# A change to a kernel

A Trainium2 kernel in raw Bass. Each change is traced through the code before it is run; then its result is given, and at the end why.

## The inputs

The reference program's inputs, by name, type and shape:

~~~text
L0_attn_x: float32 [4, 1024, 128]
L0_attn_log_A_diag: float32 [128, 16]
L0_attn_B_w: float32 [16, 128]
L0_attn_C_w: float32 [128, 16]
L0_attn_D_vec: float32 [128]
L0_ffn_ln1_w: float32 [128]
L0_ffn_ln1_b: float32 [128]
L0_ffn_ln2_w: float32 [128]
L0_ffn_ln2_b: float32 [128]
L0_ffn_conv_w: float32 [128, 1, 3]
L0_ffn_attn_w: float32 [128, 384]
L0_ffn_proj_w: float32 [128, 128]
L0_ffn_router_w: float32 [128, 4]
L0_ffn_expert_wv: float32 [4, 128, 1024]
L0_ffn_expert_proj: float32 [4, 512, 128]
~~~

## The kernel

This version passes the check below. Parts that the changes do not touch are left out, as marked.

~~~python
from contextlib import ExitStack
import numpy as np
import concourse.bass as bass
# ... lines 4 to 9 stand in the diff
P = 128
NB = 4
T = 1024
D = 128
S = 16
CH = 8
G = D * S // P
NH = 16
HD = 8
HG = 4
KT = T // P
NE = 4
# ... lines 22 to 27 stand in the diff
VC = 9
VW = 32
C_IDENT, C_MASKQ, C_MASKK = 0, P, 2 * P
C_COS, C_SIN = 3 * P, 3 * P + T
C_DS = C_SIN + T
C_DD = C_DS + S
# ... lines 34 to 40 stand in the diff
    c[:, C_IDENT:C_IDENT + P] = np.eye(P)
    c[:, C_MASKQ:C_MASKQ + P] = np.where(n[None, :] > n[:, None], MASKED, 0.0)
    c[:, C_MASKK:C_MASKK + P] = np.where(n[:, None] > n[None, :], MASKED, 0.0)
    inv = (1.0 / 10000.0 ** (np.arange(0, HD, 2, dtype=np.float32) / HD)).astype(np.float32)
# ... lines 45 to 48 left out
    c[:, C_DS:C_DS + S] = (n % S)[:, None] == np.arange(S)[None, :]
    c[:, C_DD:C_DD + 8] = (n // S)[:, None] == np.arange(8)[None, :]
    j = n // S
    r = np.arange(CH)
# ... lines 53 to 58 stand in the diff
        self.eng, self.sem, self.base, self.n = eng, sem, 0, 0
    def done(self, ins):
        ins.then_inc(self.sem, 1)
        self.n += 1
    def sync(self):
        self.eng.wait_ge(self.sem, self.base + self.n)
    def link(self, ins):
        self.done(ins)
        self.sync()
# ... lines 68 to 86 left out
def place(n, heads, i):
    at = heads.index(i)
    per = 4 if n == 128 else 2 if n == 256 else 1
    return at // per, (at % per) * n
def layer_kernel(nc, const, x, log_a, b_w, c_w, d_vec, ln1_w, ln1_b, ln2_w, ln2_b, conv_w,
                 attn_w, proj_w, router_w, expert_wv, expert_proj, out):
    ctx = ExitStack()
    with ctx:
        def sb(name, shape, dt=F32):
            return ctx.enter_context(nc.sbuf_tensor(name, shape, dt))
        def sem(name):
# ... lines 98 to 103 stand in the diff
        mask_k = sb("mask_k", [P, P], BF16)
        w_qkv = sb("w_qkv", [P, 3 * D])
        w_rot = sb("w_rot", [P, 2 * D])
        w_proj = sb("w_proj", [P, D])
        w_router = sb("w_router", [P, NE])
        vecs = sb("vecs", [P, 8])
        x1 = sb("x1", [P, NB, CH, D])
        v_all = sb("v_all", [P, NB, KT, NH, VC])
        o_all = sb("o_all", [P, NB, KT, D])
        eps_t = sb("eps_t", [P, 1])
        ones = sb("ones", [32, P])
        zero3 = sb("zero3", [3, T], BF16)
        region = nc.sbuf_base + 64 - nc.sbuf_base % 64
        class Region:
# ... lines 118 to 124 stand in the diff
                return t
        ra = Region()
        cos = ra("cos", [P, T])
        sin = ra("sin", [P, T])
# ... lines 129 to 164 left out
        rb = Region()
# ... lines 166 to 169 left out
        oT = [rb(f"oT{n}", [P, 512]) for n in range(2)]
        mx = [rb(f"mx{n}", [P, 4, KT]) for n in range(2)]
        mxb = [rb(f"mxb{n}", [P, 4, 4]) for n in range(2)]
        m_neg = rb("m_neg", [32, P])
# ... lines 174 to 190 stand in the diff
        scc = [rc(f"scc{u}", [P, 4, CH]) for u in range(2)]
# ... lines 192 to 202 stand in the diff
        s_weights = sem("weights_loaded")
        s_experts = sem("experts_loaded")
        s_set_act = sem("setup_act")
        s_set_dve = sem("setup_dve")
# ... lines 207 to 252 left out
        s_on = sem("half_normalised")
# ... lines 254 to 258 left out
        s_acc = [sem(f"acc_started{u}") for u in range(2)]
        s_varc = [sem(f"variance2_ready{u}") for u in range(2)]
        s_sdc = [sem(f"deviation2_ready{u}") for u in range(2)]
        s_zz = [sem(f"zz_ready{u}") for u in range(2)]
        s_zt = [sem(f"zz_transposed{u}") for u in range(2)]
# ... lines 264 to 287 stand in the diff
                (cst[:, :], const[:, 0:C_COS]), (small[:, :], const[:, C_DS:C_ALL]),
                (lg_d[:, :], log_a), (cw_d[:, :], c_w),
                (lg_g[:, :], log_a.rearrange("(g e) s -> g (e s)", e=8)),
                (cw_g[:, :], c_w.rearrange("(g e) s -> g (e s)", e=8)),
                (bw_s[:, :], b_w), (dv[:, :], d_vec.rearrange("(d o) -> d o", o=1)),
            ):
                sp.dma_start(dst, src).then_inc(s_params, 16)
            for u in range(2):
                sp.dma_start(xt[u][:, :, :], x_v[u]).then_inc(s_x[u], 16)
            for dst, src in (
# ... lines 298 to 303 left out
                (vecs[:, 3:4], ln2_b.rearrange("(d o) -> d o", o=1)),
                (vecs[:, 4:7], conv_w.rearrange("c o k -> c (o k)")),
            ):
                sp.dma_start(dst, src).then_inc(s_weights, 16)
            for u in range(2):
                sp.wait_ge(s_xtr[u], 1)
                sp.dma_start(xt[u][:, :, :], x_v[2 + u]).then_inc(s_x[u], 16)
            with sp.Fori(0, 2) as i:
                for k, dram in ((0, q_parts), (1, k_parts)):
                    for u in range(2):
                        for j, s, credit in ((0, s_cast1, 0), (1, s_cast2, 0), (2, s_cast3, CAST3_CREDIT)):
                            sp.wait_ge(s[k], 2 * i + u + 1 + credit)
                            dst = dram[2 * i + u].rearrange("h j d t -> j h d t")[j]
                            sp.dma_start(dst, part[k][j][:, :]
                                         ).then_inc(s_stored[k], 16)
            for k in range(2):
                sp.wait_ge(s_stored[k], 16 * 3 * NB + STORED_CREDIT)
            sp.wait_ge(s_clear, 2)
            def stage(b, g):
                q_g = q_parts[b].rearrange("h j d t -> (j d) h t")[:, 4 * g:4 * g + 4, :]
                k_g = k_parts[b].rearrange("h j d t -> (j d) h t")[:, 4 * g:4 * g + 4, :]
                for i in range(3):
                    sp.dma_start(qs[g][24 * i:24 * i + 24, :, :], q_g).then_inc(s_stage[g], 16)
                    for j in range(3):
                        at = 24 * i + 8 * j
                        sp.dma_start(ks[g][at:at + 8, :, :], k_g[8 * i:8 * i + 8]).then_inc(s_stage[g], 16)
                sp.dma_start(qs[g][96:99, :, :], zero3[:, :].unsqueeze(1).broadcast_to([3, 4, T])
                             ).then_inc(s_stage[g], 16)
            def max_rows(n, g):
                sp.wait_ge(s_mp, n + 1)
                for j in range(3):
                    sp.dma_start(qs[g][96 + j:97 + j, :, :], m_part[j][:, :]).then_inc(s_mrow, 16)
            for g in range(HG):
# ... lines 337 to 344 stand in the diff
                    max_rows(g - 1, g - 1)
                if g >= 2:
                    sp.wait_ge(s_es, NEU * (g - 1))
                    stage(1, g - 2)
            with sp.Fori(1, NB - 1) as b:
                for g in range(HG):
                    max_rows(4 * b + g - 1, (g + 3) % 4)
                    sp.wait_ge(s_es, NEU * (4 * b + g - 1))
                    stage(b + 1 if g >= 2 else b, (g + 2) % 4)
            for g in range(HG):
                n = 4 * (NB - 1) + g
                max_rows(n - 1, (g + 3) % 4)
                if g < 2:
# ... lines 358 to 363 stand in the diff
                    sp.dma_start(out_v[2 * i + u], zz[u][:, :, :]).then_inc(s_out[u], 16)
            for u in range(2):
                sp.wait_ge(s_out[u], 32 + OUT_CREDIT)
        @block.tensor
        def _(pe):
            mm = nc.tensor.matmul
            def tp(out_, in_, k=P):
                return nc.tensor.transpose(out_, in_, ident[0:k, 0:k])
            pe.sem_inc(s_mr, MR_CREDIT)
            pe.sem_inc(s_ex, EX_CREDIT)
            for u in range(2):
# ... lines 375 to 382 stand in the diff
            tp(ps[:, 1, 0:P], a_rep[:, :, :].rearrange("d j s -> d (j s)"))
            tp(ps[:, 1, P:2 * P], c_rep[:, :, :].rearrange("d j s -> d (j s)"))
            tp(ps[:, 2, 0:G], lg_g[:, :], G)
            tp(ps[:, 2, G:2 * G], cw_g[:, :], G).then_inc(s_set_pe, 1)
# ... lines 387 to 452 left out
            def max_unit(n, b, g, idx):
# ... lines 454 to 457 left out
                pe.wait_ge(s_mr, NMU * n + idx - 1 + MR_CREDIT)
# ... lines 459 to 469 left out
            def exp_unit(n, g, idx):
# ... lines 471 to 474 left out
                pe.wait_ge(s_ex, NEU * n + idx - 1 + EX_CREDIT)
                diag = q0 == P * j
                for h in heads:
                    bank, col = place(nq, heads, h)
                    first = col == 0
# ... lines 480 to 488 left out
            def weigh(n, par, idx):
# ... lines 490 to 494 left out
                pe.wait_ge(s_ex, NEU * n + idx + 1 + EX_CREDIT)
# ... lines 496 to 500 left out
            def turn_max(n, par):
                pe.wait_ge(s_mg, n + 1)
                tp(ps[0:32, MISC, 0:P], mx[par][:, :, :].rearrange("p h t -> p (h t)")).then_inc(s_mt, 1)
# ... lines 504 to 508 left out
            def step(mn, mb, mg, en, eg, first_exp=False, last_exp=False):
# ... lines 510 to 516 left out
                for k in range(NEU):
# ... lines 518 to 521 left out
                    if k == 2 and not first_exp:
                        pe.wait_ge(s_on, 2 * en - 1)
                        turn_out(en - 1, 1)
                    if k == 5:
                        if not first_exp:
                            pe.wait_ge(s_on, 2 * en)
# ... lines 528 to 552 left out
            step(None, None, None, 4 * NB - 2, 2)
            step(None, None, None, 4 * NB - 1, 3, last_exp=True)
            pe.wait_ge(s_on, 2 * 4 * NB - 1)
            turn_out(4 * NB - 1, 1)
# ... lines 557 to 564 stand in the diff
                        last = tp(ps[:, 4 * u + t // 4, (t % 4) * P:(t % 4 + 1) * P], o_in[u][:, t, :])
                    last.then_inc(s_otr[u], 1)
                for u in range(2):
                    pe.wait_ge(s_oca[u], i + 1)
                    for r in range(CH):
                        last = mm(ps[:, 4 * u + 2 + r // 4, (r % 4) * P:(r % 4 + 1) * P],
                                  ocT[u][:, :, r], w_proj[:, :], start=(r % 4 == 0), stop=True,
                                  skip_group_check=True)
                    last.then_inc(s_pj[u], 1)
                for u in range(2):
                    pe.wait_ge(s_zz[u], i + 1)
# ... lines 576 to 578 left out
                for u in range(2):
                    pe.wait_ge(s_h2[u], i + 1)
                    for r in range(CH):
                        last = mm(ps[:, 4 * u + 2, r * NE:(r + 1) * NE], h2T[u][:, r, :], w_router[:, :],
# ... lines 583 to 615 stand in the diff
            for k in range(2):
                act.sem_inc(s_stored[k], STORED_CREDIT)
            act.sem_inc(s_pv, PV_CREDIT)
            act.sem_inc(s_ot, OT_CREDIT)
            act.wait_ge(s_params, 16 * 8)
            A(lg_d[:, :], lg_d[:, :], ACT.Exp)
            A(lg_g[:, :], lg_g[:, :], ACT.Exp).then_inc(s_set_act, 1)
            act.wait_ge(s_set_dve, 2)
            A(pu[:, :], aT[:, :], ACT.Exp, scale=small[:, C_PU - C_DS:C_PU - C_DS + 1])
            for r in range(CH):
                at = C_PI - C_DS + r
# ... lines 627 to 631 left out
            with act.Fori(0, 2) as i:
# ... lines 633 to 636 left out
                for m in range(2):
                    for u in range(2):
                        act.wait_ge(s_var[u], 2 * i + m + 1)
                        src = mv[u][:, :, 1] if m == 0 else sc[u][:, 3, :]
                        A(sc[u][:, 4 * m, :], src, ACT.Sqrt, bias=eps_t[:, 0:1]).then_inc(s_sd[u], 1)
# ... lines 642 to 649 left out
                for k in range(2):
                    for u in range(2):
# ... lines 652 to 654 left out
                        A(part[k][0][:, :], tq[k][:, :], ACT.Copy).then_inc(s_cast1[k], 1)
                        act.wait_ge(s_rest1[k], m + 1)
                        A(part[k][1][:, :], tr[k][:, :], ACT.Copy).then_inc(s_cast2[k], 1)
# ... lines 658 to 663 left out
            def negate_max(n, first=False):
# ... lines 665 to 667 left out
                A(m_neg[:, :], ps[0:32, 5, 0:P], ACT.Copy, scale=-1.0).then_inc(s_mn, 1)
            def copy_out(n, half):
# ... lines 670 to 672 left out
                A(oT[half][:, :], ps[:, 4, :], ACT.Copy).then_inc(s_oc, 1)
            def exps(n, max_n):
                for k, (half, j, q0, nq, heads) in enumerate(EXPU):
# ... lines 676 to 679 left out
                    if nq == 384:
                        src = ps[:, pair:pair + 2, 0:nq]
                        dst = pT[k % 4][:, 0:w].rearrange("p (h q) -> p h q", h=2)
                    else:
                        src = banks(pair, 2)[:, 0:w]
                        dst = pT[k % 4][:, 0:w]
                    A(dst, src, ACT.Exp, scale=SCALE).then_inc(s_ex, 1)
# ... lines 687 to 699 left out
            with act.Fori(0, 2) as i:
                for u in range(2):
                    act.wait_ge(s_otr[u], i + 1 + OTR_CREDIT)
# ... lines 703 to 721 stand in the diff
            V = nc.vector
            chain = Chain(dve, s_dve)
            for k in range(2):
                dve.sem_inc(s_cast3[k], CAST3_CREDIT)
            def merge_halves(to, stats, tmp):
                m0, m1, v0, v1 = (stats[:, :, c] for c in (1, 4, 2, 5))
                V.tensor_tensor(tmp[:, 0, :], m0, m1, ALU.add)
                V.tensor_tensor(tmp[:, 1, :], m0, m1, ALU.subtract)
                chain.link(V.tensor_tensor(tmp[:, 2, :], v0, v1, ALU.add))
                V.tensor_scalar(to[:, :, 0], tmp[:, 0, :], 0.5, None, ALU.mult)
                chain.link(V.scalar_tensor_tensor(out=tmp[:, 3, :], in0=tmp[:, 1, :], scalar=0.25,
                                                  in1=tmp[:, 1, :], op0=ALU.mult, op1=ALU.mult))
                return V.scalar_tensor_tensor(out=to[:, :, 1], in0=tmp[:, 2, :], scalar=1.0 / D,
                                              in1=tmp[:, 3, :], op0=ALU.mult, op1=ALU.add)
            V.memset(eps_t[:, :], EPS)
            V.memset(b_pad[:, :], 0.0)
            for u in range(2):
                V.memset(hT[u][:, 0:2], 0.0)
            V.memset(zero3[:, :], 0.0)
            dve.wait_ge(s_params, 16 * 8)
            V.tensor_copy(ident_b[:, :], ident)
            V.tensor_copy(mask_q[:, :], cst[:, C_MASKQ:C_MASKQ + P])
            V.tensor_copy(mask_k[:, :], cst[:, C_MASKK:C_MASKK + P])
            V.tensor_scalar(diag_d[:, :], ident, dv[:, 0:1], None, ALU.mult)
            V.tensor_copy(c_rep[:, :, :], cw_d[:, :].unsqueeze(1).broadcast_to([P, CH, S]))
# ... lines 747 to 750 left out
            V.tensor_tensor(diag_d[:, :], diag_d[:, :], ident, ALU.add).then_inc(s_set_dve, 1)
# ... lines 752 to 767 left out
            for r in range(CH):
                at = C_CM - C_DS + r
# ... lines 770 to 775 left out
            base = chain.n
            with dve.Fori(0, 2) as i:
# ... lines 778 to 791 left out
                for u in range(2):
# ... lines 793 to 796 left out
                    merge_halves(mv[u], st[u], hv[u]).then_inc(s_var[u], 1)
                for u in range(2):
# ... lines 799 to 808 left out
                    V.reciprocal(sc[u][:, 5, :], sc[u][:, 4, :]).then_inc(s_x1[u], 1)
                for u in range(2):
                    dve.wait_ge(s_hT[u], i + 1)
                    for k in range(3):
                        if k == 0:
                            ins = V.tensor_scalar(hc[u][:, :], hT[u][:, 0:T], vecs[:, 4:5], None, ALU.mult)
                        else:
                            ins = V.scalar_tensor_tensor(out=hc[u][:, :], in0=hT[u][:, k:T + k],
# ... lines 817 to 820 left out
                        else:
                            ins.then_inc(s_hc[u], 1)
# ... lines 823 to 831 left out
            for k in range(2):
                dve.wait_ge(s_stored[k], 16 * 3 * NB + STORED_CREDIT)
# ... lines 834 to 841 left out
            def reduce_unit(n, par, idx):
                t, k0, nk, heads, chunk = MAXU[idx]
                dve.wait_ge(s_ms, NMU * n + idx + 1)
# ... lines 845 to 847 left out
                V.tensor_reduce(dst, ps[:, 6 + idx % 2, 0:m * nk].rearrange("p (h k) -> p h k", h=m),
                                AX_X, ALU.max).then_inc(s_mr, 1)
# ... lines 850 to 853 left out
            def normalise(n, b, eg, half):
# ... lines 855 to 859 left out
                V.tensor_tensor(dst, o[:, :, :, 0:HD], rden[half][:, :, :].unsqueeze(3).broadcast_to([P, 4, 4, HD]),
                                ALU.mult).then_inc(s_on, 1)
# ... lines 862 to 880 left out
            base = chain.base + chain.n
            with dve.Fori(1, NB) as b:
# ... lines 883 to 885 left out
                         b - 1 if g < 3 else b)
                assert chain.n == B_CHAIN, chain.n
            chain.base, chain.n = base + B_CHAIN * (NB - 1), 0
# ... lines 889 to 912 stand in the diff
                                    banks(4 * u + 2, 2).rearrange("p (r d) -> p r d", d=D), ALU.add
                                    ).then_inc(s_x2[u], 1)
                for u in range(2):
# ... lines 916 to 922 stand in the diff
                    pk = pick[u]
                    chain.link(V.tensor_reduce(lmax[u][:, :], lg, AX_X, ALU.max))
                    chain.link(V.tensor_tensor(pk[:, :, :], lg, lmax[u][:, :].unsqueeze(2).broadcast_to([P, CH, NE]),
# ... lines 926 to 974 stand in the diff
            for k in range(2):
                w = w_qkv[:, k * D:(k + 1) * D].rearrange("c (h a d) -> c h a d", a=2, d=HD // 2)
                r = w_rot[:, k * D:(k + 1) * D].rearrange("c (h a d) -> c h a d", a=2, d=HD // 2)
# ... lines 978 to 983 left out
            G_.memset(decay[:, :, 0:1], 0.0).then_inc(s_set_pool, 1)
            with pool.Fori(0, 2) as i:
# ... lines 986 to 990 left out
                for k in range(2):
                    for u in range(2):
                        m = 2 * i + u
                        pool.wait_ge(s_rope[u], 2 * i + k + 1 + ROPE_CREDIT)
                        G_.tensor_tensor(tq[k][:, :], tq[k][:, :], tr[k][:, :], ALU.add).then_inc(s_sum[k], 1)
# ... lines 996 to 1003 left out
            for k in range(2):
                pool.wait_ge(s_stored[k], 16 * 3 * NB + STORED_CREDIT)
# ... lines 1006 to 1010 left out
            G_.memset(vs[1][:, :, :, :].rearrange("p t h c -> p (t h c)"), 0.0).then_inc(s_clear, 1)
# ... lines 1012 to 1016 left out
            def max_parts(n, first=False):
# ... lines 1018 to 1020 left out
                G_.tensor_tensor(m_part[0][:, :], m_neg[:, :], ones[:, :], ALU.mult).then_inc(s_mpc, 1)
                pool.wait_ge(s_mpc, 3 * n + 1)
                G_.tensor_tensor(m_res[:, :], m_neg[:, :], m_part[0][:, :], ALU.subtract).then_inc(s_mpc, 1)
                pool.wait_ge(s_mpc, 3 * n + 2)
                G_.tensor_tensor(m_part[1][:, :], m_res[:, :], ones[:, :], ALU.mult).then_inc(s_mpc, 1)
                pool.wait_ge(s_mpc, 3 * n + 3)
                G_.tensor_tensor(m_part[2][:, :], m_res[:, :], m_part[1][:, :], ALU.subtract).then_inc(s_mp, 1)
# ... lines 1028 to 1040 left out
            with pool.Fori(0, 2) as i:
                for u in range(2):
                    pool.wait_ge(s_otr[u], i + OTR_CREDIT)
                    pool.wait_ge(s_on, 2 * 4 * NB)
# ... lines 1045 to 1052 stand in the diff
_OUTS = [((NB, T, D), "float32")]
def kernel(**inputs):
    import numpy as _np
    import concourse.bacc as _bacc
# ... lines 1057 to 1064 left out
    for i, (shape, dtype) in enumerate(_OUTS):
# ... lines 1066 to 1070 left out
~~~

## The check

Each version is built for the chip and then run in the instruction-level simulator with its race detector on. The run must end, and the outputs must be finite and agree with the reference within bounds. A version can fail by a data race, a semaphore race, a deadlock, NaN or inf, wrong values, a read of memory that it has not written, or a refusal by the build. The simulator fills memory that was never written with NaN and refuses most reads of bytes that still belong to an earlier tile.

## Change 1, to the kernel above

~~~diff
--- before.py
+++ after.py
@@ -4,6 +4,7 @@
 from concourse import mybir
 F32 = mybir.dt.float32
 BF16 = mybir.dt.bfloat16
+U32 = mybir.dt.uint32
 ALU = mybir.AluOpType
 ACT = mybir.ActivationFunctionType
 AX_X = mybir.AxisListType.X
@@ -22,6 +23,10 @@
 DFF = 512
 FT = DFF // P
 EPS = 1e-5
+TILES = NB * KT + NE
+REGION = NB * T + P
+ROWS = NE * REGION + NE * P
+WE = 2 * DFF + FT * D
 MASKED = -1e30
 RATE_MAX = 1e4
 SCALE = float(1.0 / np.sqrt(np.float32(HD)))
@@ -34,7 +39,13 @@
 C_PU = C_DD + 8
 C_PI = C_PU + 1
 C_CM = C_PI + CH
-C_ALL = C_CM + CH
+C_ONE = C_CM + CH
+C_LOW = C_ONE + P
+C_K = C_LOW + P
+C_TI = C_K + NB * KT
+C_ER = C_TI + TILES
+C_P = C_ER + NE
+C_ALL = C_P + 1
 def constants():
     c = np.zeros((P, C_ALL), np.float32)
     n = np.arange(P)
@@ -53,6 +64,12 @@
     c[:, C_PU] = -(CH - 1 - j)
     c[:, C_PI:C_PI + CH] = -np.maximum(r[None, :] - j[:, None], 0)
     c[:, C_CM:C_CM + CH] = r[None, :] >= j[:, None]
+    c[:, C_ONE:C_ONE + P] = 1.0
+    c[:, C_LOW:C_LOW + P] = n[:, None] < n[None, :]
+    c[:, C_K:C_K + NB * KT] = P * np.arange(NB * KT)
+    c[:, C_TI:C_TI + TILES] = np.arange(TILES)
+    c[:, C_ER:C_ER + NE] = REGION * np.arange(NE) - 1
+    c[:, C_P] = n
     return c
 class Chain:
     def __init__(self, eng, sem):
@@ -98,6 +115,8 @@
             return ctx.enter_context(nc.semaphore(name))
         cst = sb("cst", [P, C_COS])
         small = sb("small", [P, C_ALL - C_DS])
+        def con(at, n):
+            return small[:, at - C_DS:at - C_DS + n]
         ident = cst[:, C_IDENT:C_IDENT + P]
         ident_b = sb("ident_b", [P, P], BF16)
         mask_q = sb("mask_q", [P, P], BF16)
@@ -118,7 +137,7 @@
             def __init__(self):
                 self.at = region
             def __call__(self, name, shape, dt=F32):
-                size = int(np.prod(shape[1:])) * (4 if dt == F32 else 2)
+                size = int(np.prod(shape[1:])) * (2 if dt == BF16 else 4)
                 t = nc.alloc_sbuf_tensor_at(name, shape, dt, offset=self.at)
                 self.at += -(-size // 64) * 64
                 assert self.at <= nc.sbuf_usable_end, (name, self.at)
@@ -174,17 +193,13 @@
         m_res = rb("m_res", [32, P])
         m_part = [rb(f"m_part{j}", [32, P], BF16) for j in range(3)]
         rden = [rb(f"rden{n}", [P, 4, 4]) for n in range(2)]
-        w_val = rb("w_val", [P, NE, 2 * DFF])
-        w_out = rb("w_out", [P, NE, FT, D])
+        w_exp = rb("w_exp", [P, NE, WE])
         rc = Region()
         o_in = [rc(f"o_in{u}", [P, KT, D]) for u in range(2)]
         ocT = [rc(f"ocT{u}", [P, P, CH]) for u in range(2)]
         x2 = [rc(f"x2{u}", [P, CH, D]) for u in range(2)]
-        acc = [rc(f"acc{u}", [P, CH, D]) for u in range(2)]
         zz = [rc(f"zz{u}", [P, CH, D]) for u in range(2)]
         h2T = [rc(f"h2T{u}", [P, CH, P]) for u in range(2)]
-        gate = [rc(f"gate{n}", [P, 512]) for n in range(3)]
-        act_v = [rc(f"act_v{n}", [P, FT, 512]) for n in range(2)]
         stc = [rc(f"stc{u}", [P, CH, 6]) for u in range(2)]
         mvc = [rc(f"mvc{u}", [P, CH, 2]) for u in range(2)]
         hvc = [rc(f"hvc{u}", [P, 4, CH]) for u in range(2)]
@@ -192,11 +207,39 @@
         lmax = [rc(f"lmax{u}", [P, CH]) for u in range(2)]
         pick = [rc(f"pick{u}", [P, CH, NE]) for u in range(2)]
         left = [rc(f"left{u}", [P, CH]) for u in range(2)]
+        rowc = [rc(f"rowc{u}", [P, NE]) for u in range(2)]
+        incl = [rc(f"incl{u}", [P, CH, NE]) for u in range(2)]
+        offs = [rc(f"offs{u}", [P, NE]) for u in range(2)]
+        rank = [rc(f"rank{u}", [P, CH]) for u in range(2)]
+        count = rc("count", [P, NE])
+        zero8 = rc("zero8", [P, CH])
+        dest = rc("dest", [P, NB, CH], U32)
+        dest_now = [rc(f"dest_now{u}", [P, CH], U32) for u in range(2)]
+        tail = rc("tail", [P, NE], U32)
+        zrow = rc("zrow", [P, D])
+        above = rc("above", [P, NE, NB * KT])
+        tiles_e = rc("tiles_e", [P, NE])
+        cum_e = rc("cum_e", [P, NE])
+        jump_e = rc("jump_e", [P, NE])
+        past = rc("past", [P, TILES, NE])
+        past_j = rc("past_j", [P, TILES, NE])
+        tile_f = rc("tile_f", [P, 2, TILES])
+        tile_expert = rc("tile_expert", [P, TILES], U32)
+        tile_row = rc("tile_row", [P, TILES], U32)
+        h_row = [rc(f"h_row{k}", [P, D]) for k in range(4)]
+        hT_t = [rc(f"hT_t{k}", [P, P]) for k in range(2)]
+        w_st = [rc(f"w_st{k}", [P, WE]) for k in range(2)]
+        gate = [rc(f"gate{k}", [P, FT, P]) for k in range(2)]
+        act_v = [rc(f"act_v{k}", [P, FT, P]) for k in range(2)]
+        y_row = [rc(f"y_row{k}", [P, D]) for k in range(4)]
+        assert rc.at <= rb.at - 4 * NE * WE
         ps = ctx.enter_context(nc.psum_tensor("ps", [P, 8, 512], F32))
         def banks(a, n):
             return ps[:, a:a + n, :].rearrange("p a c -> p (a c)")
         q_parts = nc.dram_tensor("q_parts", (NB, NH, 3, HD, T), BF16, kind="Internal").ap()
         k_parts = nc.dram_tensor("k_parts", (NB, NH, 3, HD, T), BF16, kind="Internal").ap()
+        h_sorted = nc.dram_tensor("h_sorted", (ROWS, D), F32, kind="Internal").ap()
+        y_sorted = nc.dram_tensor("y_sorted", (ROWS, D), F32, kind="Internal").ap()
         x_v = x.rearrange("b (p r) d -> b p r d", r=CH)
         out_v = out.rearrange("b (p r) d -> b p r d", r=CH)
         s_params = sem("params_loaded")
@@ -264,24 +307,41 @@
         s_h2 = [sem(f"h2T_ready{u}") for u in range(2)]
         s_lg = [sem(f"logits_ready{u}") for u in range(2)]
         s_pk = [sem(f"experts_picked{u}") for u in range(2)]
+        s_rc = [sem(f"rows_counted{u}") for u in range(2)]
+        s_rp = [sem(f"ranks_ready{u}") for u in range(2)]
+        s_dest = [sem(f"rows_chosen{u}") for u in range(2)]
+        s_scat = [sem(f"tokens_scattered{u}") for u in range(2)]
+        s_zfree = [sem(f"zz_free{u}") for u in range(2)]
+        s_plan = sem("tiles_planned")
+        s_tail = sem("tails_cleared")
+        s_zero = sem("spare_rows_cleared")
+        s_hrow = [sem(f"tokens_loaded{k}") for k in range(4)]
+        s_tT = sem("tokens_transposed")
+        s_hTt = sem("tokens_turned")
+        s_wst = sem("expert_weights_copied")
         s_gv = sem("gate_value_ready")
         s_sg = sem("gate_silu_ready")
         s_av = sem("activations_ready")
         s_yy = sem("expert_out_ready")
-        s_ya = sem("expert_out_added")
+        s_yr = sem("expert_out_copied")
+        s_yst = [sem(f"expert_out_stored{k}") for k in range(4)]
+        s_yg = [sem(f"expert_out_gathered{u}") for u in range(2)]
+        s_fin = [sem(f"sum_ready{u}") for u in range(2)]
         s_res = [sem(f"result_ready{u}") for u in range(2)]
         s_out = [sem(f"result_stored{u}") for u in range(2)]
         block = ctx.enter_context(nc.Block())
         VC_CREDIT = ROPE_CREDIT = CAST3_CREDIT = 1
         STORED_CREDIT = 16
         MR_CREDIT, EX_CREDIT, PV_CREDIT, OC_CREDIT, OT_CREDIT = 2, 2, 4, 1, 2
-        OTR_CREDIT, OUT_CREDIT, AV_CREDIT, YA_CREDIT = 1, 16, 1, 1
+        OTR_CREDIT, OUT_CREDIT, ZFREE_CREDIT, PK_CREDIT = 1, 16, 1, 1
         NMU, NEU = len(MAXU), len(EXPU)
         STAGE = 16 * 13
         MROW = 16 * 3
         HALF0 = sum(1 for e in EXPU if e[0] == 0)
-        UNITS = 2 * NE * 2 * FT
-        CHUNKS = 2 * NE * 2
+        def tile_turn(k, slot):
+            if isinstance(k, int):
+                return 16 * (k // 4 + 1)
+            return 4 * (k - slot) + 16
         @block.sync
         def _(sp):
             for dst, src in (
@@ -337,8 +397,9 @@
                 stage(0, g)
                 if g == 1:
                     for e in range(NE):
-                        sp.dma_start(w_val[:, e, :], expert_wv[e]).then_inc(s_experts, 16)
-                        sp.dma_start(w_out[:, e, :, :], expert_proj[e].rearrange("(f p) d -> p f d", p=P)
+                        sp.dma_start(w_exp[:, e, 0:2 * DFF], expert_wv[e]).then_inc(s_experts, 16)
+                        sp.dma_start(w_exp[:, e, 2 * DFF:WE].rearrange("p (f d) -> p f d", d=D),
+                                     expert_proj[e].rearrange("(f p) d -> p f d", p=P)
                                      ).then_inc(s_experts, 16)
             for g in range(HG):
                 if g >= 1:
@@ -358,6 +419,32 @@
                     sp.wait_ge(s_es, NEU * (n - 1))
                     stage(NB - 1, g + 2)
             max_rows(4 * NB - 1, 3)
+            sp.wait_ge(s_plan, 1)
+            for e in range(NE):
+                at = NE * REGION + e * P
+                sp.dma_start(h_sorted[at:at + P, :], zrow[:, :]).then_inc(s_zero, 16)
+            sp.wait_ge(s_zero, 16 * NE)
+            sp.wait_ge(s_plan, 2)
+            for u in range(2):
+                sp.wait_ge(s_scat[u], 16 * 2 * CH)
+            sp.wait_ge(s_tail, 16 * NE)
+            def load_tile(k, slot, wait=True):
+                if wait:
+                    sp.wait_ge(s_tT, k - 3)
+                row = sp.value_load(tile_row[0:1, bass.ds(k, 1)], min_val=0, max_val=ROWS - P)
+                sp.dma_start(h_row[slot][:, :], h_sorted[bass.ds(row, P), :]).then_inc(s_hrow[slot], 16)
+            def store_tile(k, slot):
+                sp.wait_ge(s_yr, k + 1)
+                row = sp.value_load(tile_row[0:1, bass.ds(k, 1)], min_val=0, max_val=ROWS - P)
+                sp.dma_start(y_sorted[bass.ds(row, P), :], y_row[slot][:, :]).then_inc(s_yst[slot], 16)
+            for k in range(4):
+                load_tile(k, k, wait=False)
+            with sp.Fori(0, TILES // 4 - 1) as m:
+                for j in range(4):
+                    load_tile(4 * m + 4 + j, j)
+                    store_tile(4 * m + j, j)
+            for j in range(4):
+                store_tile(TILES - 4 + j, j)
             with sp.Fori(0, 2) as i:
                 for u in range(2):
                     sp.wait_ge(s_res[u], i + 1)
@@ -375,8 +462,8 @@
                 pe.sem_inc(s_vc[u], VC_CREDIT)
                 pe.sem_inc(s_rope[u], ROPE_CREDIT)
             pe.sem_inc(s_oc, OC_CREDIT)
-            pe.sem_inc(s_av, AV_CREDIT)
-            pe.sem_inc(s_ya, YA_CREDIT)
+            for u in range(2):
+                pe.sem_inc(s_rp[u], PK_CREDIT)
             pe.wait_ge(s_params, 16 * 8)
             tp(ps[:, 0, 0:S], bw_s[:, :], S).then_inc(s_set_pe, 1)
             pe.wait_ge(s_set_dve, 1)
@@ -557,8 +644,6 @@
             pe.wait_ge(s_on, 2 * 4 * NB)
             pe.wait_ge(s_experts, 16 * 2 * NE)
             with pe.Fori(0, 2) as i:
-                pe.wait_ge(s_av, UNITS * i + AV_CREDIT)
-                pe.wait_ge(s_ya, CHUNKS * i + YA_CREDIT)
                 for u in range(2):
                     pe.wait_ge(s_oin[u], i + 1)
                     for t in range(KT):
@@ -583,33 +668,53 @@
                                   start=(r == 0), stop=True, skip_group_check=True)
                     last.then_inc(s_lg[u], 1)
                 for u in range(2):
-                    pe.wait_ge(s_pk[u], i + 1)
-                def down(c):
-                    e = c // 2 % NE
-                    pe.wait_ge(s_av, UNITS * i + FT * (c + 1) + AV_CREDIT)
-                    if c >= 2:
-                        pe.wait_ge(s_ya, CHUNKS * i + c - 1 + YA_CREDIT)
-                    for r in range(4):
-                        for f in range(FT):
-                            last = mm(ps[:, 6 + c % 2, r * P:(r + 1) * P], act_v[c % 2][:, f, r * P:(r + 1) * P],
-                                      w_out[:, e, f, :], start=(r == 0 and f == 0), stop=(f == FT - 1),
-                                      skip_group_check=True)
-                    last.then_inc(s_yy, 1)
-                for c in range(CHUNKS):
-                    u, e, ch = c // (2 * NE), c // 2 % NE, c % 2
-                    for f in range(FT):
-                        idx = FT * c + f
-                        if idx >= 3:
-                            pe.wait_ge(s_av, UNITS * i + idx - 2 + AV_CREDIT)
-                        for v in range(2):
-                            col = v * DFF + f * P
-                            last = mm(ps[:, 2 * (idx % 3) + v, :], w_val[:, e, col:col + P],
-                                      h2T[u][:, 4 * ch:4 * ch + 4, :].rearrange("p r t -> p (r t)"),
-                                      start=True, stop=True)
+                    pe.wait_ge(s_rc[u], i + 1)
+                    mm(ps[:, 4 * u + 3, 0:NE], con(C_LOW, P), rowc[u][:, :], start=True, stop=True,
+                       skip_group_check=True)
+                    mm(ps[:, 4 * u + 3, NE:2 * NE], con(C_ONE, P), rowc[u][:, :], start=False, stop=True,
+                       skip_group_check=True).then_inc(s_rp[u], 1)
+            for u in range(2):
+                pe.wait_ge(s_dest[u], 2)
+            def turn_tile(k, s4, s2):
+                pe.wait_ge(s_hrow[s4], tile_turn(k, s4))
+                tp(ps[:, 4 + s2, 0:P], h_row[s4][:, :]).then_inc(s_tT, 1)
+            def up(k, s2, first=False):
+                pe.wait_ge(s_hTt, k + 1)
+                pe.wait_ge(s_wst, k + 1)
+                if not first:
+                    pe.wait_ge(s_av, 2 * (k - 1))
+                for f in range(FT):
+                    for v in range(2):
+                        last = mm(ps[:, 2 * s2 + v, f * P:(f + 1) * P], w_st[s2][:, v * DFF + f * P:v * DFF + (f + 1) * P],
+                                  hT_t[s2][:, :], start=(f == 0), stop=True, skip_group_check=True)
+                    if f % 2:
                         last.then_inc(s_gv, 1)
-                    if c:
-                        down(c - 1)
-                down(CHUNKS - 1)
+            def down(k, s2, first=False):
+                pe.wait_ge(s_av, 2 * (k + 1))
+                if not first:
+                    pe.wait_ge(s_yr, k - 1)
+                for f in range(FT):
+                    last = mm(ps[:, 6 + s2, 0:D], act_v[s2][:, f, :], w_st[s2][:, 2 * DFF + f * D:2 * DFF + (f + 1) * D],
+                              start=(f == 0), stop=(f == FT - 1))
+                last.then_inc(s_yy, 1)
+            turn_tile(0, 0, 0)
+            up(0, 0, first=True)
+            turn_tile(1, 1, 1)
+            def work(k, j, start=2):
+                up(k, j % 2, first=(start < 2))
+                turn_tile(k + 1, (j + 1) % 4, (j + 1) % 2)
+                down(k - 1, (j + 1) % 2, first=(start < 3))
+            work(1, 1, 1)
+            work(2, 2, 2)
+            work(3, 3, 3)
+            with pe.Fori(1, TILES // 4 - 1) as m:
+                for j in range(4):
+                    work(4 * m + j, j, 4)
+            for j in range(3):
+                work(TILES - 4 + j, j, 4)
+            up(TILES - 1, 1)
+            down(TILES - 2, 0)
+            down(TILES - 1, 1)
         @block.scalar
         def _(act):
             A = nc.scalar.activation
@@ -703,19 +808,42 @@
                     A(ocT[u][:, :, :].rearrange("c p r -> c (p r)"), banks(4 * u, 2), ACT.Copy
                       ).then_inc(s_oca[u], 1)
                 for u in range(2):
-                    act.wait_ge(s_varc[u], 2 * i + 1)
+                    act.wait_ge(s_varc[u], i + 1)
                     A(scc[u][:, 0, :], mvc[u][:, :, 1], ACT.Sqrt, bias=eps_t[:, 0:1]).then_inc(s_sdc[u], 1)
                 for u in range(2):
                     act.wait_ge(s_zt[u], i + 1)
                     A(h2T[u][:, :, :].rearrange("c r p -> c (r p)"), banks(4 * u, 2), ACT.Identity,
                       scale=vecs[:, 2:3], bias=vecs[:, 3:4]).then_inc(s_h2[u], 1)
-                for idx in range(UNITS):
-                    act.wait_ge(s_gv, UNITS * i + idx + 1)
-                    if idx >= 3:
-                        act.wait_ge(s_av, UNITS * i + idx - 2 + AV_CREDIT)
-                    A(gate[idx % 3][:, :], ps[:, 2 * (idx % 3), :], ACT.Silu).then_inc(s_sg, 1)
-                for u in range(2):
-                    act.wait_ge(s_varc[u], 2 * i + 2)
+            def turned(k, s2, first=False):
+                act.wait_ge(s_tT, k + 1)
+                if not first:
+                    act.wait_ge(s_gv, 2 * (k - 1))
+                A(hT_t[s2][:, :], ps[:, 4 + s2, 0:P], ACT.Identity, scale=vecs[:, 2:3], bias=vecs[:, 3:4]
+                  ).then_inc(s_hTt, 1)
+            def silu(k, s2, first=False):
+                for h in range(2):
+                    act.wait_ge(s_gv, 2 * k + h + 1)
+                    if h == 0 and not first:
+                        act.wait_ge(s_av, 2 * (k - 1))
+                    A(gate[s2][:, 2 * h:2 * h + 2, :], ps[:, 2 * s2, 256 * h:256 * h + 256].rearrange(
+                        "p (f t) -> p f t", t=P), ACT.Silu).then_inc(s_sg, 1)
+            turned(0, 0, first=True)
+            silu(0, 0, first=True)
+            turned(1, 1, first=True)
+            for k in range(1, 4):
+                silu(k, k % 2, first=(k < 2))
+                turned(k + 1, (k + 1) % 2)
+            with act.Fori(1, TILES // 4 - 1) as m:
+                for j in range(4):
+                    silu(4 * m + j, j % 2)
+                    turned(4 * m + j + 1, (j + 1) % 2)
+            for k in range(TILES - 4, TILES):
+                silu(k, k % 2)
+                if k < TILES - 1:
+                    turned(k + 1, (k + 1) % 2)
+            with act.Fori(0, 2) as i:
+                for u in range(2):
+                    act.wait_ge(s_varc[u], 2 + i + 1)
                     A(scc[u][:, 0, :], mvc[u][:, :, 1], ACT.Sqrt, bias=eps_t[:, 0:1]).then_inc(s_sdc[u], 1)
         @block.vector
         def _(dve):
@@ -889,24 +1017,27 @@
             step(None, None, 4 * NB - 2, NB - 1, 2, NB - 1)
             step(None, None, 4 * NB - 1, NB - 1, 3, NB - 1)
             normalise(4 * NB - 1, NB - 1, 3, 1)
-            C_CHAIN = 30
+            def moments(u, src):
+                for r in range(CH):
+                    last = V.bn_stats(stc[u][:, r, :], src[:, r, :])
+                chain.link(last)
+                merge_halves(mvc[u], stc[u], hvc[u]).then_inc(s_varc[u], 1)
+            def normal(u, src, count_, free, signal):
+                dve.wait_ge(s_sdc[u], count_)
+                dve.wait_ge(s_varc[u], count_)
+                chain.link(V.reciprocal(scc[u][:, 1, :], scc[u][:, 0, :]))
+                free()
+                for r in range(CH):
+                    last = V.tensor_scalar(zz[u][:, r, :], src[:, r, :], mvc[u][:, r, 0:1],
+                                           scc[u][:, 1, r:r + 1], ALU.subtract, ALU.mult)
+                last.then_inc(signal, 1)
+            V.memset(zrow[:, :], 0.0).then_inc(s_plan, 1)
+            V.memset(zero8[:, :], 0.0)
+            chain.link(V.memset(count[:, :], 0.0))
+            C_CHAIN = 36
             base = chain.base + chain.n
             with dve.Fori(0, 2) as i:
                 chain.base, chain.n = base + C_CHAIN * i, 0
-                def moments(u, src):
-                    for r in range(CH):
-                        last = V.bn_stats(stc[u][:, r, :], src[:, r, :])
-                    chain.link(last)
-                    merge_halves(mvc[u], stc[u], hvc[u]).then_inc(s_varc[u], 1)
-                def normal(u, src, count, free, signal):
-                    dve.wait_ge(s_sdc[u], count)
-                    dve.wait_ge(s_varc[u], count)
-                    chain.link(V.reciprocal(scc[u][:, 1, :], scc[u][:, 0, :]))
-                    free()
-                    for r in range(CH):
-                        last = V.tensor_scalar(zz[u][:, r, :], src[:, r, :], mvc[u][:, r, 0:1],
-                                               scc[u][:, 1, r:r + 1], ALU.subtract, ALU.mult)
-                    last.then_inc(signal, 1)
                 for u in range(2):
                     dve.wait_ge(s_pj[u], i + 1)
                     V.tensor_tensor(x2[u][:, :, :], x1[:, 2 * i + u, :, :],
@@ -916,7 +1047,7 @@
                     dve.wait_ge(s_x2[u], i + 1)
                     moments(u, x2[u])
                 for u in range(2):
-                    normal(u, x2[u], 2 * i + 1, lambda: dve.wait_ge(s_out[u], 16 * i + OUT_CREDIT), s_zz[u])
+                    normal(u, x2[u], i + 1, lambda: dve.wait_ge(s_zfree[u], i + ZFREE_CREDIT), s_zz[u])
                 for u in range(2):
                     dve.wait_ge(s_lg[u], i + 1)
                     lg = ps[:, 4 * u + 2, 0:CH * NE].rearrange("p (r e) -> p r e", e=NE)
@@ -926,49 +1057,94 @@
                                                ALU.is_ge))
                     chain.link(V.tensor_scalar(left[u][:, :], pk[:, :, 0], -1.0, 1.0, ALU.mult, ALU.add))
                     for e in range(1, NE):
-                        ins = V.tensor_tensor(pk[:, :, e], pk[:, :, e], left[u][:, :], ALU.mult)
-                        if e == NE - 1:
-                            ins.then_inc(s_pk[u], 1)
-                        else:
-                            chain.link(ins)
+                        chain.link(V.tensor_tensor(pk[:, :, e], pk[:, :, e], left[u][:, :], ALU.mult))
+                        if e < NE - 1:
                             chain.link(V.tensor_tensor(left[u][:, :], left[u][:, :], pk[:, :, e], ALU.subtract))
-                def add(c):
-                    u, e, ch = c // (2 * NE), c // 2 % NE, c % 2
-                    dve.wait_ge(s_yy, CHUNKS * i + c + 1)
-                    dve.wait_ge(s_ya, CHUNKS * i + c + YA_CREDIT)
-                    if c == 0:
-                        for w in range(2):
-                            dve.wait_ge(s_acc[w], i + 1)
-                            dve.wait_ge(s_pk[w], i + 1)
-                    for r in range(4):
-                        last = V.scalar_tensor_tensor(
-                            out=acc[u][:, 4 * ch + r, :], in0=ps[:, 6 + c % 2, r * P:(r + 1) * P],
-                            scalar=pick[u][:, 4 * ch + r, e:e + 1], in1=acc[u][:, 4 * ch + r, :],
-                            op0=ALU.mult, op1=ALU.add)
-                    last.then_inc(s_ya, 1)
-                for c in range(CHUNKS):
-                    for f in range(FT):
-                        idx = FT * c + f
-                        dve.wait_ge(s_sg, UNITS * i + idx + 1)
-                        if f == 0 and c >= 2:
-                            dve.wait_ge(s_yy, CHUNKS * i + c - 1)
-                        V.tensor_tensor(act_v[c % 2][:, f, :], ps[:, 2 * (idx % 3) + 1, :], gate[idx % 3][:, :],
-                                        ALU.mult).then_inc(s_av, 1)
-                        if f == 2 and c:
-                            add(c - 1)
-                add(CHUNKS - 1)
-                dve.wait_ge(s_ya, CHUNKS * (i + 1) + YA_CREDIT)
-                for u in range(2):
-                    moments(u, acc[u])
-                for u in range(2):
-                    normal(u, acc[u], 2 * i + 2, lambda: None, s_res[u])
+                    V.tensor_reduce(rowc[u][:, :], pk[:, :, :].rearrange("p r e -> p e r"), AX_X, ALU.add
+                                    ).then_inc(s_rc[u], 1)
+                    for e in range(NE):
+                        last = V.tensor_tensor_scan(incl[u][:, :, e], pk[:, :, e], zero8[:, :], 0.0, ALU.add, ALU.add)
+                    chain.link(last)
+                for u in range(2):
+                    dve.wait_ge(s_rp[u], i + 1 + PK_CREDIT)
+                    chain.link(V.tensor_tensor(offs[u][:, :], ps[:, 4 * u + 3, 0:NE], count[:, :], ALU.add))
+                    V.tensor_tensor(count[:, :], ps[:, 4 * u + 3, NE:2 * NE], count[:, :], ALU.add)
+                    chain.link(V.tensor_tensor(offs[u][:, :], offs[u][:, :], con(C_ER, NE), ALU.add))
+                    chain.link(V.tensor_tensor(incl[u][:, :, :], incl[u][:, :, :],
+                                               offs[u][:, :].unsqueeze(1).broadcast_to([P, CH, NE]), ALU.add))
+                    chain.link(V.tensor_tensor(incl[u][:, :, :], incl[u][:, :, :], pick[u][:, :, :], ALU.mult))
+                    chain.link(V.tensor_reduce(rank[u][:, :], incl[u][:, :, :], AX_X, ALU.add))
+                    V.tensor_copy(dest[:, 2 * i + u, :], rank[u][:, :])
+                    V.tensor_copy(dest_now[u][:, :], rank[u][:, :]).then_inc(s_dest[u], 1)
                 assert chain.n == C_CHAIN, chain.n
+            chain.base, chain.n = base + 2 * C_CHAIN, 0
+            V.tensor_tensor(above[:, :, :], count[:, :].unsqueeze(2).broadcast_to([P, NE, NB * KT]),
+                            con(C_K, NB * KT).unsqueeze(1).broadcast_to([P, NE, NB * KT]), ALU.is_gt)
+            chain.link(V.tensor_scalar(offs[0][:, :], count[:, :], con(C_P, 1), None, ALU.add))
+            V.tensor_reduce(tiles_e[:, :], above[:, :, :], AX_X, ALU.add)
+            chain.link(V.tensor_tensor(offs[1][:, :], offs[0][:, :], con(C_ER, NE), ALU.add))
+            chain.link(V.tensor_scalar(tail[:, :], offs[1][:, :], 1.0, None, ALU.add))
+            chain.link(V.tensor_copy(cum_e[:, :], tiles_e[:, :]))
+            for e in range(1, NE):
+                chain.link(V.tensor_tensor(cum_e[:, e:e + 1], cum_e[:, e:e + 1], cum_e[:, e - 1:e], ALU.add))
+            V.tensor_scalar(jump_e[:, :], tiles_e[:, :], -float(P), float(REGION), ALU.mult, ALU.add)
+            chain.link(V.tensor_tensor(past[:, :, :], con(C_TI, TILES).unsqueeze(2).broadcast_to([P, TILES, NE]),
+                                       cum_e[:, :].unsqueeze(1).broadcast_to([P, TILES, NE]), ALU.is_ge))
+            chain.link(V.tensor_tensor(past_j[:, :, :], past[:, :, :],
+                                       jump_e[:, :].unsqueeze(1).broadcast_to([P, TILES, NE]), ALU.mult))
+            V.tensor_reduce(tile_f[:, 0, :], past[:, :, :], AX_X, ALU.add)
+            chain.link(V.tensor_reduce(tile_f[:, 1, :], past_j[:, :, :], AX_X, ALU.add))
+            V.tensor_scalar(tile_expert[:, :], tile_f[:, 0, :], float(NE - 1), None, ALU.min)
+            V.scalar_tensor_tensor(out=tile_row[:, :], in0=con(C_TI, TILES), scalar=float(P), in1=tile_f[:, 1, :],
+                                   op0=ALU.mult, op1=ALU.add).then_inc(s_plan, 1)
+            def weigh_values(k, s2):
+                for h in range(2):
+                    dve.wait_ge(s_sg, 2 * k + h + 1)
+                    V.tensor_tensor(act_v[s2][:, 2 * h:2 * h + 2, :],
+                                    ps[:, 2 * s2 + 1, 256 * h:256 * h + 256].rearrange("p (f t) -> p f t", t=P),
+                                    gate[s2][:, 2 * h:2 * h + 2, :], ALU.mult).then_inc(s_av, 1)
+            def copy_y(k, s4, first=False):
+                dve.wait_ge(s_yy, k + 1)
+                if not first:
+                    dve.wait_ge(s_yst[s4], tile_turn(k, s4) - 16)
+                V.tensor_copy(y_row[s4][:, :], ps[:, 6 + s4 % 2, 0:D]).then_inc(s_yr, 1)
+            weigh_values(0, 0)
+            for k in range(1, 4):
+                weigh_values(k, k % 2)
+                copy_y(k - 1, k - 1, first=True)
+            weigh_values(4, 0)
+            copy_y(3, 3, first=True)
+            for k in range(5, 8):
+                weigh_values(k, k % 2)
+                copy_y(k - 1, (k - 1) % 4)
+            with dve.Fori(2, TILES // 4) as m:
+                for j in range(4):
+                    weigh_values(4 * m + j, j % 2)
+                    copy_y(4 * m + j - 1, (j + 3) % 4)
+            copy_y(TILES - 1, 3)
+            for u in range(2):
+                dve.wait_ge(s_acc[u], 2)
+            F_CHAIN = 8
+            base = chain.base + chain.n
+            with dve.Fori(0, 2) as i:
+                chain.base, chain.n = base + F_CHAIN * i, 0
+                for u in range(2):
+                    dve.wait_ge(s_yg[u], 16 * CH * (i + 1))
+                    V.tensor_tensor(x2[u][:, :, :], x2[u][:, :, :], x1[:, 2 * i + u, :, :], ALU.add
+                                    ).then_inc(s_fin[u], 1)
+                for u in range(2):
+                    dve.wait_ge(s_fin[u], i + 1)
+                    moments(u, x2[u])
+                for u in range(2):
+                    normal(u, x2[u], 2 + i + 1, lambda: dve.wait_ge(s_out[u], 16 * i + OUT_CREDIT), s_res[u])
+                assert chain.n == F_CHAIN, chain.n
         @block.gpsimd
         def _(pool):
             G_ = nc.gpsimd
             for u in range(2):
                 pool.sem_inc(s_otr[u], OTR_CREDIT)
                 pool.sem_inc(s_out[u], OUT_CREDIT)
+                pool.sem_inc(s_zfree[u], ZFREE_CREDIT)
             G_.memset(ones[:, :], 1.0).then_inc(s_pool, 1)
             G_.memset(v_all[:, :, :, :, :].rearrange("p b t h c -> p (b t h c)"), 1.0).then_inc(s_pool, 1)
             pool.wait_ge(s_weights, 16 * 10)
@@ -1045,8 +1221,46 @@
                     G_.tensor_copy(o_in[u][:, :, :], o_all[:, 2 * i + u, :, :]).then_inc(s_oin[u], 1)
                 for u in range(2):
                     pool.wait_ge(s_x2[u], i + 1)
-                    G_.tensor_tensor(acc[u][:, :, :], x1[:, 2 * i + u, :, :], x2[u][:, :, :], ALU.add
+                    pool.wait_ge(s_on, 2 * 4 * NB)
+                    G_.tensor_tensor(x1[:, 2 * i + u, :, :], x1[:, 2 * i + u, :, :], x2[u][:, :, :], ALU.add
                                      ).then_inc(s_acc[u], 1)
+                for u in range(2):
+                    pool.wait_ge(s_on, 2 * 4 * NB)
+                    pool.wait_ge(s_dest[u], i + 1)
+                    for r in range(CH):
+                        G_.indirect_dma_start(
+                            out=h_sorted, out_offset=bass.IndirectOffsetOnAxis(ap=dest_now[u][:, r:r + 1], axis=0),
+                            in_=zz[u][:, r, :], in_offset=None).then_inc(s_scat[u], 16)
+                for u in range(2):
+                    pool.wait_ge(s_scat[u], 16 * CH * (i + 1))
+                    pool.sem_inc(s_zfree[u], 1)
+            pool.wait_ge(s_plan, 2)
+            for e in range(NE):
+                G_.indirect_dma_start(out=h_sorted, out_offset=bass.IndirectOffsetOnAxis(ap=tail[:, e:e + 1], axis=0),
+                                      in_=zrow[:, :], in_offset=None).then_inc(s_tail, 16)
+            def copy_weights(k, s2, first=False):
+                if not first:
+                    pool.wait_ge(s_yy, k - 1)
+                e = pool.value_load(tile_expert[0:1, bass.ds(k, 1)], min_val=0, max_val=NE - 1)
+                G_.tensor_copy(w_st[s2][:, :], w_exp[:, e, :]).then_inc(s_wst, 1)
+            for k in range(4):
+                copy_weights(k, k % 2, first=(k < 2))
+            with pool.Fori(1, TILES // 4) as m:
+                for j in range(4):
+                    copy_weights(4 * m + j, j % 2)
+            for k in range(4):
+                pool.wait_ge(s_yst[k], tile_turn(TILES - 4 + k, k))
+            for u in range(2):
+                pool.wait_ge(s_acc[u], 2)
+            for i in range(2):
+                for u in range(2):
+                    if i > 0:
+                        pool.wait_ge(s_res[u], i)
+                    for r in range(CH):
+                        G_.indirect_dma_start(
+                            out=x2[u][:, r, :], out_offset=None, in_=y_sorted,
+                            in_offset=bass.IndirectOffsetOnAxis(ap=dest[:, 2 * i + u, r:r + 1], axis=0)
+                        ).then_inc(s_yg[u], 16)
 _INS = ["L0_attn_x", "L0_attn_log_A_diag", "L0_attn_B_w", "L0_attn_C_w", "L0_attn_D_vec", "L0_ffn_ln1_w",
         "L0_ffn_ln1_b", "L0_ffn_ln2_w", "L0_ffn_ln2_b", "L0_ffn_conv_w", "L0_ffn_attn_w", "L0_ffn_proj_w",
         "L0_ffn_router_w", "L0_ffn_expert_wv", "L0_ffn_expert_proj"]
~~~

### Trace

1. Hunks in order.
 - Constants: TILES=36, REGION=4224, ROWS=17408, WE=1536. Columns C_ONE..C_P are added to `small`, about 1.3 KiB.
 - `con()` is a view of `small`. Region sizing now takes 4 bytes for anything not BF16.
 - `w_val`/`w_out` become `w_exp`. `acc` and the old gate/act_v go; rank, plan and tile buffers come into `rc`. DRAM gains `h_sorted` and `y_sorted`.
 - Semaphores: s_ya goes out of use; about 29 are added.
 - SP: new expert loads, spare-row zeros, tile loads and stores.
 - PE: waits on s_av/s_ya dropped from the loop, rank matmuls into bank 4u+3, then turn/up/down on banks 4-5, 0-3, 6-7.
 - ACT: turned/silu, and s_varc counts i+1 and 2+i+1.
 - DVE: ranking, planning, weigh_values, copy_y, final norm.
 - Pool: x1 in-place add, scatters, tails, weight copies, gathers.

2. Space. `w_exp` is 4·1536·4 = 24576 bytes, the same as `w_val` plus `w_out`. In `rc`, 30720 bytes go (acc 8192, gate 6144, act_v 16384). In come h_row 2048, hT_t 1024, w_st 12288, gate 4096, act_v 4096, y_row 2048, which is 25600, plus about 4 KiB of small tensors. The growth is small or negative. The `rb` total cannot be formed because lines 166-169 are left out.

3. Does `V.memset(zrow...)` overwrite live attention data? It follows `normalise(4 * NB - 1, NB - 1, 3, 1)`, and PE's `turn_out(4 * NB - 1, 1)` is the last attention PE instruction. The waits inside normalise are left out, but its input is that turn's output, so earlier qs/ks/pT reads are past. SP reads zrow only after `sp.wait_ge(s_plan, 1)`.

4. Chain counts. The first loop: moments 3·2 and normal 2 give 8. Picking is 3 + 5 + 1 = 9 per u, so 26. Ranking is 5 per u, so 36 = C_CHAIN. The last loop is 2·(3+1) = 8 = F_CHAIN. Both asserts hold.

5. PE trip i=1 without the s_av/s_ya waits.
 - Banks 0,1,4,5 were read by ACT for h2T, and PE passed `pe.wait_ge(s_h2[u], i + 1)`.
 - Bank 4u+2 logits were read before s_rc.
 - Bank 4u+3 rank reads precede s_dest. Pool waits s_dest ≥ 1 before its second o_in copy, and PE needs s_oin ≥ 2. This holds.

6. Rank values. The first rank matmul has start=True, which clears the bank's bits; the second, start=False, lands on clear columns NE:2NE and overwrites, as the Trainium skill's PSUM page states for flag 0. LOW[k,m] is k<m, an exclusive prefix; the scan is inclusive, and C_ER carries -1. So dest = e·4224 + rank, all below 2^24. `count` is updated after the linked read, and the next link orders it.

7. Planning. Tiles needed lie between 32 and 35, and TILES is 36. For k past the total, row = 4·REGION + (k-total)·128, at most +384, inside the NE·P zeroed spare rows. Tails cover 128 rows after each count. Every h_sorted row a tile reads therefore has a writer, and SP waits s_zero 64, s_scat 256 per u and s_tail 64. The four increments per semaphore match.

8. Scatter reuse. DVE trip 1 writes zz and later dest_now after `s_zfree[u] >= 2`, which Pool gives only after s_scat reaches 128. Pool reads `w_exp` without waiting on s_experts, but its s_plan ≥ 2 follows PE's s_experts wait through s_pj. Both are ordered.

9. Tile loop counts. SP: loads 0-3, then m=0..7 loads 4..35 and stores 0..31, then 32..35. load(4) waits s_tT ≥ 1; load(35) waits 32. For k=7, slot 3, tile_turn gives 4·4+16 = 32, the second load. copy_y at m=2, j=0 is k=7, slot 3: wait 16, one earlier store. PE: work(1..3), m=1..7 gives 4..31, then 32..34, up(35), down(34), down(35). Nothing waits on its own successor.

10. Tile buffer reuse. turned(k) waits s_gv ≥ 2(k-1), so up(k-2) is done with hT_t. up(k) waits s_av ≥ 2(k-1), so weigh(k-2) has left its banks. weigh(k) follows copy_y(k-2), which waited s_yy ≥ k-1, so act_v is free. w_st waits s_yy ≥ k-1. All close on whole-tile reuse.

11. Does the half-tile handoff keep engines out of one bank at once? In up, f runs 0..3 into `ps[:, 2 * s2 + v, f * P:(f + 1) * P]`, so all four f share banks 2·s2 and 2·s2+1. The increment is `if f % 2: last.then_inc(s_gv, 1)`: after f=1 and again after f=3.
 For k=0, s_gv=1 comes when columns 0:256 of banks 0 and 1 are done. PE has no wait before f=2, and writes columns 256:384 of banks 0 and 1, then 384:512.
 ACT silu(0), h=0, waits `2 * k + h + 1` = 1, and reads `ps[:, 2 * s2, 256 * h:256 * h + 256]`, bank 0 columns 0:256. Nothing orders that read with the f=2 and f=3 writes to bank 0, all four quadrants. DVE's weigh_values h=0 then waits s_sg ≥ 1 and reads bank 1, also unordered with PE's f=2, f=3 writes.
 The bytes are disjoint, but the Trainium skill's PSUM page says a TensorE write and another engine's access to one bank and quadrant collide even at disjoint columns, and that colliding reads return wrong data. The same holds at k=17 (banks 2,3; s_gv 35) and k=35 (s_gv 71).

12. A second look at the pair ACT/DVE: silu h=1 reads bank 2·s2 while weigh h=0 reads bank 2·s2+1, different banks. down and copy_y alternate 6 and 7, and turn_tile and turned alternate 4 and 5. Only the up halves share a bank.

13. Final phase. Gathers wait s_yst 144 = 9 stores per slot; trip 1 waits s_res ≥ 1 before refilling x2. DVE waits s_yg 128 and 256. s_varc and s_sdc of 3 and 4 match four moments per u. zz is rewritten after s_out 32. It closes. The value is x1 + x2 + y, as acc was.

14. Weighing. Arithmetic, counts and slot reuse hold. The unordered pair is `s_gv` raised mid-bank, with ACT (then DVE) reading a bank that PE is still writing, first at tile 0. The forecast is a PSUM bank conflict; the doubt is whether disjoint columns are counted, in which case it would pass.

Verdict before the run: it fails with a data race (chance of passing: 36 in 100).

### Result

The version failed with a data race.

~~~text
PsumBankConflict: PSUM bank conflict (core 0): Activation READ(ps) and the earlier PE WRITE(ps) both use PSUM bank 0, partitions 0-31, and nothing orders them: the earlier instruction is PE instruction #3693 and engine Activation is only synchronized with PE instructions through #3690.
Prior Instruction I-4135 :  PE Matmult out=[dt.float32@ps_set+384:[[4096, 128], [1, 128]]] in=[dt.float32@hT_t0_185_set:[[128, 128], [1, 128]], dt.float32@w_st0_187_set+384:[[1536, 128], [1, 128]]] start_tensor_calc=False stop_tensor_calc=True tile_size=(128, 128) tile_position=(0, 0) 
Current Instruction I-5304 : ACT Activation wait:S[gate_value_ready]>=1 out=[dt.float32@gate0_189_set:[[512, 128], [1, 256]]] in=[dt.float32@ps_set:[[4096, 128], [1, 256]], 0, 1, 0] func=ActivationFunctionType.Silu  update:S[gate_silu_ready]++1
~~~

## Trying a fix

Step 11 found this. ACT's `gate_value_ready` wait for 1 is silu(0), h=0, reading bank 0; PE's unordered write at `ps_set+384` is `up`'s f=3, v=0. ACT must wait for both of the tile's increments. DVE inherits that order through `s_sg`.

~~~diff
--- before.py
+++ after.py
@@ -823,5 +823,5 @@
             def silu(k, s2, first=False):
                 for h in range(2):
-                    act.wait_ge(s_gv, 2 * k + h + 1)
+                    act.wait_ge(s_gv, 2 * k + 2)
                     if h == 0 and not first:
                         act.wait_ge(s_av, 2 * (k - 1))
~~~

The count 2k+2 is reached only by f=3, v=1, so both banks are finished before ACT, and then DVE, reads them. The last tile waits for 72, the total that PE gives. `up` has no wait between its halves, so no cycle arises, and its next use of the banks waits on `s_av`. No space changes. The remaining risk is a later fault in tile traffic or gathers that the early stop hid. Chance of passing: 86 in 100.

The patched version passed the check.

The run confirms that waiting for 2k+2 removes the conflict and that no later fault shows; the patched version was not run on a chip. It cures the fault, since both banks are finished before ACT and DVE read them. It gives up the overlap of the first half's Silu and multiply with the second half's matmuls of the same tile. Moving both increments behind the `f` loop of `up` would also do.

## Why change 1 failed

The rule is in the Trainium skill's PSUM page: two engines may not use one bank and quadrant at once, even at disjoint columns. Before the change one matmul per `v` filled its bank, and `last.then_inc(s_gv, 1)` followed both. A chip meets the same fault: the page reports an error status and wrong data for a TensorE write meeting a ScalarE read.

The trace in hindsight. Step 11 decided it, and step 12 rightly found no other shared bank in the tile loop.

Step 7 is false in a detail: "The four increments per semaphore match" covers s_scat, but each `s_scat[u]` gets 8 increments on each of 2 trips, sixteen in all, which make its 256. Only s_zero and s_tail get four.

Step 2's `rb` total and the inside of normalise in step 3 rest on left-out lines.

Step 14's doubt about disjoint columns is settled: the checker counts them. The step's "in which case it would pass" is reversed as written, since the version would pass only if they were not counted.

The message does not name the DVE read of bank 1 in step 11, but the printed lines leave it unordered with f=2 and f=3. The patched version orders it as well, through `s_sg`.

To carry over. When a PSUM result is handed over in column pieces, check whether the producer's matmuls after each increment still write the bank that the consumer reads; if they do, either the count that the consumer waits for must follow the last write to that bank and quadrant, not only the last write to those columns, or the producer must wait for the consumer's read before it writes that bank and quadrant again.
